# A change to a kernel

A Trainium2 kernel in Tile. Each change is traced through the code before it is run; then its result is given, and at the end why.

## The reference

~~~python
import numpy as np
import jax
import jax.numpy as jnp
def _softmax(x, axis=-1):
    return jax.nn.softmax(x, axis=axis)
def _gelu(x):
    return jax.nn.gelu(x, approximate=True)
def _silu(x):
    return jax.nn.silu(x)
def _sigmoid(x):
    return jax.nn.sigmoid(x)
def _layernorm(x, axis=-1, eps=1e-05):
    m = jnp.mean(x, axis=axis, keepdims=True)
    v = jnp.var(x, axis=axis, keepdims=True)
    return (x - m) / jnp.sqrt(v + eps)
def _scatter_add(tgt, idx, src, axis=0):
    return tgt.at[idx].add(src)
def _segment_sum(src, seg, n):
    return jax.ops.segment_sum(src, seg, n)
kernel_name = 'mk_macaron_d1_jaxref_r4_e671de'
def setup_inputs(seed: int=0):
    np.random.seed(seed)
    _w = jnp.asarray
    def _L0_attn_setup():
        import jax, jax.numpy as jnp
        import numpy as np
        EMB, HEADS = (256, 16)
        S = EMB // HEADS
        key = jax.random.key(seed)
        ks = jax.random.split(key, 7)
        b, t = (2, 512)
        sc = 0.02
        return {'x': jax.random.normal(ks[0], (b, t, EMB), jnp.float32), 'W_down': jax.random.normal(ks[1], (EMB, EMB), jnp.float32) * sc, 'tokeys': jax.random.normal(ks[2], (HEADS, S, S), jnp.float32) * sc, 'toqueries': jax.random.normal(ks[3], (HEADS, S, S), jnp.float32) * sc, 'tovalues': jax.random.normal(ks[4], (HEADS, S, S), jnp.float32) * sc, 'W_unify': jax.random.normal(ks[5], (EMB, EMB), jnp.float32) * sc, 'b_unify': jax.random.normal(ks[6], (EMB,), jnp.float32) * sc}
    _L0_attn_in = _L0_attn_setup()
    def _L0_ffn_setup():
        import jax, jax.numpy as jnp
        import numpy as np
        E = 8
        C = 320
        D = 256
        H = 1024
        B, S = (4, 512)
        key = jax.random.key(seed)
        ks = jax.random.split(key, 12)
        sc = 0.02
        return {'input': jax.random.normal(ks[0], (B, S, D), jnp.float32), 'router_w': jax.random.normal(ks[1], (D, E), jnp.float32) * sc, 'router_b': jnp.zeros((E,), jnp.float32), 'w1': jax.random.normal(ks[2], (E, D, H), jnp.float32) * sc, 'b1': jnp.zeros((E, H), jnp.float32), 'w2': jax.random.normal(ks[3], (E, H, D), jnp.float32) * sc, 'b2': jnp.zeros((E, D), jnp.float32), 'ow1': jax.random.normal(ks[4], (D, H), jnp.float32) * sc, 'ob1': jnp.zeros((H,), jnp.float32), 'ow2': jax.random.normal(ks[5], (H, D), jnp.float32) * sc, 'ob2': jnp.zeros((D,), jnp.float32)}
    _L0_ffn_in = _L0_ffn_setup()
    _d = {'L0_attn_x': _L0_attn_in['x'], 'L0_attn_W_down': _L0_attn_in['W_down'], 'L0_attn_tokeys': _L0_attn_in['tokeys'], 'L0_attn_toqueries': _L0_attn_in['toqueries'], 'L0_attn_tovalues': _L0_attn_in['tovalues'], 'L0_attn_W_unify': _L0_attn_in['W_unify'], 'L0_attn_b_unify': _L0_attn_in['b_unify'], 'L0_ffn_router_w': _L0_ffn_in['router_w'], 'L0_ffn_router_b': _L0_ffn_in['router_b'], 'L0_ffn_w1': _L0_ffn_in['w1'], 'L0_ffn_b1': _L0_ffn_in['b1'], 'L0_ffn_w2': _L0_ffn_in['w2'], 'L0_ffn_b2': _L0_ffn_in['b2'], 'L0_ffn_ow1': _L0_ffn_in['ow1'], 'L0_ffn_ob1': _L0_ffn_in['ob1'], 'L0_ffn_ow2': _L0_ffn_in['ow2'], 'L0_ffn_ob2': _L0_ffn_in['ob2']}
    _x0 = _d['L0_attn_x']
    _d['L0_attn_x'] = jax.random.normal(jax.random.fold_in(jax.random.key(seed), 1), (8, 1024, 256), dtype=_x0.dtype)
    del _x0
    return _d
def reference(L0_attn_x, L0_attn_W_down, L0_attn_tokeys, L0_attn_toqueries, L0_attn_tovalues, L0_attn_W_unify, L0_attn_b_unify, L0_ffn_router_w, L0_ffn_router_b, L0_ffn_w1, L0_ffn_b1, L0_ffn_w2, L0_ffn_b2, L0_ffn_ow1, L0_ffn_ob1, L0_ffn_ow2, L0_ffn_ob2):
    def _L0_attn_ref(x, W_down, tokeys, toqueries, tovalues, W_unify, b_unify):
        import jax, jax.numpy as jnp
        import numpy as np
        EMB, HEADS = (256, 16)
        S = EMB // HEADS
        b, t, e = x.shape
        h, s = (HEADS, S)
        scale = s ** (-0.25)
        xd = (x @ W_down).reshape(b, t, h, s)
        keys = jnp.einsum('bthk,hik->bthi', xd, tokeys) * scale
        queries = jnp.einsum('bthk,hik->bthi', xd, toqueries) * scale
        values = jnp.einsum('bthk,hik->bthi', xd, tovalues)
        dot = jnp.einsum('bqhs,bkhs->bhqk', queries, keys)
        attn = jax.nn.softmax(dot, axis=-1)
        out = jnp.einsum('bhqk,bkhs->bqhs', attn, values).reshape(b, t, e)
        return out @ W_unify + b_unify
    def _L0_ffn_ref(input, router_w, router_b, w1, b1, w2, b2, ow1, ob1, ow2, ob2):
        import jax, jax.numpy as jnp
        import numpy as np
        E = 8
        C = 320
        D = 256
        H = 1024
        B, S = (4, 512)
        Bq, Sq, Dq = input.shape
        N = Bq * Sq
        xf = input.reshape(N, Dq)
        probs = jax.nn.softmax(xf @ router_w + router_b, axis=-1)
        eid = jnp.argmax(probs, axis=-1)
        onehot = jax.nn.one_hot(eid, E, dtype=xf.dtype)
        rank = (jnp.cumsum(onehot, axis=0)[jnp.arange(N), eid] - 1.0).astype(jnp.int32)
        valid = rank < C
        pos = jnp.where(valid, rank, 0)
        vmask = valid.astype(xf.dtype)[:, None]
        buf = jnp.zeros((E, C, Dq), xf.dtype).at[eid, pos].add(xf * vmask)
        h = jax.nn.relu(jnp.einsum('ecd,edh->ech', buf, w1) + b1[:, None, :])
        y = jnp.einsum('ech,ehd->ecd', h, w2) + b2[:, None, :]
        y_tok = y[eid, pos] * vmask
        yov = jax.nn.relu(xf @ ow1 + ob1) @ ow2 + ob2
        out = y_tok + yov * (1.0 - vmask)
        return out.reshape(Bq, Sq, Dq)
    x = L0_attn_x
    x = x + 0.5 * _L0_ffn_ref(_layernorm(x, axis=-1), L0_ffn_router_w, L0_ffn_router_b, L0_ffn_w1, L0_ffn_b1, L0_ffn_w2, L0_ffn_b2, L0_ffn_ow1, L0_ffn_ob1, L0_ffn_ow2, L0_ffn_ob2)
    x = x + _L0_attn_ref(_layernorm(x, axis=-1), L0_attn_W_down, L0_attn_tokeys, L0_attn_toqueries, L0_attn_tovalues, L0_attn_W_unify, L0_attn_b_unify)
    x = x + 0.5 * _L0_ffn_ref(_layernorm(x, axis=-1), L0_ffn_router_w, L0_ffn_router_b, L0_ffn_w1, L0_ffn_b1, L0_ffn_w2, L0_ffn_b2, L0_ffn_ow1, L0_ffn_ob1, L0_ffn_ow2, L0_ffn_ob2)
    return x
_drawn_inputs = setup_inputs
def setup_inputs(seed=0):
    import zlib
    import numpy as np
    out = dict(_drawn_inputs(seed))
    spreads = {'L0_ffn_router_b': (0.0, 0.1),
     'L0_ffn_b1': (0.0, 0.285),
     'L0_ffn_b2': (0.0, 0.1),
     'L0_ffn_ob1': (0.0, 0.1),
     'L0_ffn_ob2': (0.0, 0.1)}
    factors = {'L0_attn_W_down': 8.0,
     'L0_attn_tokeys': 8.0,
     'L0_attn_toqueries': 8.0,
     'L0_attn_tovalues': 8.0,
     'L0_attn_W_unify': 8.0,
     'L0_attn_b_unify': 7.205}
    for name, (base, spread) in spreads.items():
        noise = np.random.default_rng([zlib.crc32(name.encode()), seed]).standard_normal(out[name].shape)
        drawn = base * np.exp(spread * noise) if base else spread * noise
        out[name] = jnp.asarray(drawn.astype(out[name].dtype))
    for name, factor in factors.items():
        out[name] = (out[name] * factor).astype(out[name].dtype)
    return out
~~~

## The kernel

This version passes the check below. Parts that the changes do not touch are left out, as marked.

~~~python
from contextlib import ExitStack, contextmanager
import concourse.bass as bass
import concourse.tile as tile
from concourse import mybir
from concourse._compat import with_exitstack
from concourse.ap import dram_disjoint_views
# ... lines 7 to 12 stand in the diff
P = 128
B, T, D = 8, 1024, 256
N = B * T
NT = N // P
TB = T // P
KC = D // P
E, CAP, H = 8, 320, 1024
MC = H // P
SLOTS = E * CAP
HEADS, S = 16, 16
G = HEADS // 4
EPS = 1e-5
@with_exitstack
def macaron(
    ctx: ExitStack, tc, x_in, w_down, bdq, bdk, bdv, wu, b_unify,
    router_w, router_b, w1, b1t, w2, b2, ow1, ob1t, ow2, ob2, out,
):
    nc = tc.nc
    PSUM, DRAM = bass.MemoryType.PSUM, bass.MemoryType.DRAM
    const = ctx.enter_context(tc.tile_pool(name="const", bufs=1))
    dram = ctx.enter_context(tc.tile_pool(name="dram", bufs=1, space=DRAM))
    psum = {}
    def big(name):
        return psum["big"].tile([P, 1024], F32, tag="big", name=name)
    def acc(name):
        return psum["acc"].tile([P, 512], F32, tag="acc", name=name)
    @contextmanager
    def two_sizes(name):
        with tc.tile_pool(
            name=f"{name}_big", bufs=3, space=PSUM, reuse_waits="tile"
        ) as psum["big"], tc.tile_pool(
            name=f"{name}_acc", bufs=2, space=PSUM, reuse_waits="tile"
        ) as psum["acc"]:
            yield
    xs = []
    for b in range(B):
        xb = const.tile([P, TB, D], F32, tag=f"x{b}", name=f"x{b}")
        nc.sync.dma_start(
            out=xb, in_=x_in[b].rearrange("(t p) d -> p t d", p=P)
        )
        xs.append(xb)
    def xt(t):
        return xs[t // TB][:, t % TB, :]
    def load(name, src, shape, pool=const):
        t = pool.tile(shape, F32, tag=name, name=name)
        nc.scalar.dma_start(out=t, in_=src)
        return t
    rw_sb = load("rw", router_w.rearrange("(k p) e -> p k e", p=P), [P, KC, E])
    rb_sb = load("rb", router_b.partition_broadcast(P), [P, E])
    b1_sb = load("b1", b1t, [P, E * MC])
    ob1_sb = load("ob1", ob1t, [P, MC])
    ob2_sb = load("ob2", ob2.partition_broadcast(P), [P, D])
    ident = const.tile([P, P], F32, tag="ident", name="ident")
    make_identity(nc, ident)
    ones = const.tile([P, P], F32, tag="ones", name="ones")
    nc.gpsimd.memset(ones, 1.0)
    before = const.tile([P, P], F32, tag="before", name="before")
    nc.gpsimd.affine_select(
# ... lines 71 to 78 stand in the diff
        nc.gpsimd.memset(desc[:, e : e + 1], float(E - e))
        nc.gpsimd.memset(first[:, e : e + 1], float(e * CAP))
    zero = const.tile([P, D], F32, tag="zero", name="zero")
    nc.gpsimd.memset(zero, 0.0)
    bufs, ys = [], []
    for f in range(2):
        buf = dram.tile([SLOTS, D], F32, tag=f"buf{f}", name=f"buf{f}")
        y = dram.tile([SLOTS + 1, D], F32, tag=f"y{f}", name=f"y{f}")
        nc.sync.dma_start(
            out=buf.rearrange("(r p) d -> p r d", p=P),
            in_=zero.unsqueeze(1).to_broadcast([P, SLOTS // P, D]),
        )
        nc.sync.dma_start(out=y[SLOTS : SLOTS + 1, :], in_=zero[0:1, :])
        bufs.append(buf)
        ys.append(y)
    small = ctx.enter_context(tc.tile_pool(name="small", bufs=3))
    def norm_stats(name, b, mean, rstd):
        st = small.tile([P, TB, 6], F32, tag="st", name=f"st_{name}")
        mv = small.tile([P, TB, 2], F32, tag="mv", name=f"mv_{name}")
        for t in range(TB):
            nc.vector.bn_stats(st[:, t, :], xs[b][:, t, :])
            nc.vector.bn_aggr(mv[:, t, :], st[:, t, :])
        nc.vector.tensor_copy(mean, mv[:, :, 0])
        v = small.tile([P, TB], F32, tag="v", name=f"v_{name}")
        nc.vector.tensor_scalar(v, mv[:, :, 1], EPS, None, ALU.add)
        half = small.tile([P, TB], I32, tag="half", name=f"half_{name}")
        nc.vector.tensor_single_scalar(
            half, v.bitcast(I32), 1, ALU.logical_shift_right
        )
        yi = small.tile([P, TB], I32, tag="yi", name=f"yi_{name}")
        nc.vector.tensor_scalar(
            yi, half, -1.0, float(0x5F3759DF), ALU.mult, ALU.add
        )
        y = yi.bitcast(F32)
        for i in range(4):
            a = small.tile([P, TB], F32, tag="a", name=f"a_{name}_{i}")
            nc.vector.tensor_tensor(a, y, y, ALU.mult)
            nc.vector.scalar_tensor_tensor(a, a, -0.5, v, ALU.mult, ALU.mult)
            to = rstd if i == 3 else small.tile(
                [P, TB], F32, tag="yn", name=f"yn_{name}_{i}"
# ... lines 119 to 127 stand in the diff
        ps = big(f"pt_{name}").rearrange("p (k c) -> p k c", k=KC)
        at = 0
        for r, n in rows:
            for k in range(KC):
                nc.tensor.transpose(
                    ps[:, k, at : at + n], r[:n, k * P : (k + 1) * P], ident[:n, :n]
                )
            at += n
        to = pool.tile([P, KC, width], F32, tag=tag, name=name)
        nc.scalar.copy(to, ps[:, :, :width])
        return to
    class Layer:
        def __init__(self, f):
            self.f = f
            def kept(name, shape, dtype=F32):
                return const.tile(shape, dtype, tag=f"{name}{f}", name=f"{name}{f}")
            self.mean = kept("mean", [P, NT])
            self.rstd = kept("rstd", [P, NT])
            self.logits = const.tile([P, NT, E], F32, tag="logits", name=f"logits{f}")
            self.slot = kept("slot", [P, NT], I32)
            self.over = kept("over", [P, NT])
        def of(self, t):
            return self.mean[:, t : t + 1], self.rstd[:, t : t + 1]
        def route(self, pool, b):
            sl = slice(b * TB, (b + 1) * TB)
            norm_stats(f"f{self.f}_{b}", b, self.mean[:, sl], self.rstd[:, sl])
            pl = acc(f"pl_{self.f}_{b}")
            for q in range(TB // 4):
                ts = range(b * TB + 4 * q, b * TB + 4 * q + 4)
                xnt = transposed(
                    pool, "xnt", f"rT_{self.f}_{b}_{q}",
                    [(normed(pool, "xn", f"rn_{self.f}_{t}", t, *self.of(t)), P) for t in ts],
                )
                for i in range(4):
                    at = (4 * q + i) * E
                    for k in range(KC):
                        nc.tensor.matmul(
                            pl[:, at : at + E],
                            lhsT=xnt[:, k, i * P : (i + 1) * P],
                            rhs=rw_sb[:, k, :],
                            start=(k == 0),
                            stop=(k == KC - 1),
                        )
            nc.vector.tensor_tensor(
                self.logits[:, sl, :],
                pl[:, : TB * E].rearrange("p (t e) -> p t e", e=E),
                rb_sb.unsqueeze(1).to_broadcast([P, TB, E]),
                ALU.add,
            )
        def assign(self, pool):
            f = self.f
            def wide(name):
                return pool.tile([P, NT, E], F32, tag="wide", name=f"{name}{f}")
            def one(name):
                return pool.tile([P, NT], F32, tag="one", name=f"{name}{f}")
            def over_e(a):
                return a.unsqueeze(2).to_broadcast([P, NT, E])
            def over_t(a):
                return a.unsqueeze(1).to_broadcast([P, NT, E])
            top = one("top")
            nc.vector.tensor_reduce(top, self.logits, AX.X, ALU.max)
            hot = wide("hot")
            nc.vector.tensor_tensor(hot, self.logits, over_e(top), ALU.is_equal)
            nc.vector.tensor_tensor(hot, hot, over_t(desc), ALU.mult)
            best = one("best")
            nc.vector.tensor_reduce(best, hot, AX.X, ALU.max)
# ... lines 194 to 198 left out
            nc.tensor.matmul(total, lhsT=ones, rhs=flat, start=True, stop=True)
# ... lines 200 to 206 left out
            while step < NT:
                nxt = wide(f"run{step}_")
                nc.vector.tensor_copy(nxt[:, :step, :], run[:, :step, :])
                nc.vector.tensor_tensor(
                    nxt[:, step:, :], run[:, step:, :], run[:, : NT - step, :], ALU.add
# ... lines 212 to 214 left out
            nc.vector.tensor_tensor(
                place, run, inside.rearrange("p (t e) -> p t e", e=E), ALU.add
            )
            nc.vector.tensor_tensor(place, place, hot, ALU.mult)
            rank = one("rank")
            nc.vector.tensor_reduce(rank, place, AX.X, ALU.add)
            nc.vector.tensor_tensor(hot, hot, over_t(first), ALU.mult)
            row = one("row")
            nc.vector.tensor_reduce(row, hot, AX.X, ALU.add)
            nc.vector.tensor_tensor(row, row, rank, ALU.add)
            valid = one("valid")
            nc.vector.tensor_scalar(valid, rank, float(CAP), None, ALU.is_lt)
            nc.vector.scalar_tensor_tensor(
                row, row, -float(SLOTS), valid, ALU.add, ALU.mult
            )
            nc.vector.tensor_scalar(self.slot, row, float(SLOTS), None, ALU.add)
            nc.vector.tensor_scalar(self.over, valid, -0.5, 0.5, ALU.mult, ALU.add)
        def at(self, t):
            return bass.IndirectOffsetOnAxis(ap=self.slot[:, t : t + 1], axis=0)
        def dispatch(self, pool):
            views = dram_disjoint_views(bufs[self.f], NT)
            for t in range(NT):
                xn = normed(pool, "send", f"send_{self.f}_{t}", t, *self.of(t))
                nc.gpsimd.indirect_dma_start(
                    out=views[t], out_offset=self.at(t), in_=xn, in_offset=None,
                    bounds_check=SLOTS - 1, oob_is_err=False,
                )
        def hidden(self, pool, tag, name, wa, xnt, width, bias):
            hs = []
            for m in range(0, MC, 2):
                ps = big(f"ph_{name}_{m}")
                for i in range(2):
                    for k in range(KC):
                        nc.tensor.matmul(
                            ps[:, i * 512 : i * 512 + width],
                            lhsT=wa[:, k, (m + i) * P : (m + i + 1) * P],
                            rhs=xnt[:, k, :],
                            start=(k == 0),
                            stop=(k == KC - 1),
                        )
                h = pool.tile([P, 2, width], F32, tag=tag, name=f"h_{name}_{m}")
                nc.scalar.activation(
                    h[:, 0, :], ps[:, :width], AF.Relu, bias=bias[:, m : m + 1]
                )
                nc.vector.tensor_scalar(
                    h[:, 1, :], ps[:, 512 : 512 + width], bias[:, m + 1 : m + 2], 0.0,
                    ALU.add, ALU.max,
# ... lines 262 to 264 left out
        def expert(self, pool, e):
            name = f"{self.f}_{e}"
            wa = pool.tile([P, KC, H], F32, tag="wa", name=f"wa_{name}")
            wb = pool.tile([P, MC, D], F32, tag="wb", name=f"wb_{name}")
            nc.sync.dma_start(out=wa, in_=w1[e].rearrange("(k p) f -> p k f", p=P))
            nc.sync.dma_start(out=wb, in_=w2[e].rearrange("(m p) d -> p m d", p=P))
            bb = pool.tile([P, D], F32, tag="bb", name=f"bb_{name}")
            nc.sync.dma_start(out=bb, in_=b2[e].partition_broadcast(P))
            nc.gpsimd.tensor_scalar(bb, bb, 0.5, None, ALU.mult)
            rows = []
            for c in range(0, CAP, P):
                n = min(P, CAP - c)
                r = pool.tile([P, D], F32, tag="rows", name=f"rows_{name}_{c}")
                nc.sync.dma_start(
                    out=r[:n, :], in_=bufs[self.f][e * CAP + c : e * CAP + c + n, :]
                )
                rows.append((r, n))
            xnt = transposed(pool, "xet", f"eT_{name}", rows)
            hs = self.hidden(
                pool, "he", f"e{name}", wa, xnt, CAP, b1_sb[:, e * MC : (e + 1) * MC]
            )
            for c in range(0, CAP, P):
                n = min(P, CAP - c)
                ps = acc(f"pe_{name}_{c}")
                for m in range(MC):
                    nc.tensor.matmul(
                        ps[:n, :D], lhsT=hs[m][:, c : c + n], rhs=wb[:, m, :],
                        start=(m == 0), stop=(m == MC - 1),
                    )
                y = pool.tile([P, D], F32, tag="y", name=f"y_{name}_{c}")
                nc.vector.scalar_tensor_tensor(
                    y[:n, :], ps[:n, :D], 0.5, bb[:n, :], ALU.mult, ALU.add
# ... lines 297 to 300 left out
        def overflow(self, pool, q, wa, wb, store):
            f = self.f
            ts = range(4 * q, 4 * q + 4)
            xnt = transposed(
                pool, "xnt", f"oT_{f}_{q}",
                [(normed(pool, "xn", f"on_{f}_{t}", t, *self.of(t)), P) for t in ts],
            )
            hs = self.hidden(pool, "ho", f"o{f}_{q}", wa, xnt, 4 * P, ob1_sb)
            for i in range(0, 4, 2):
                ps = acc(f"po_{f}_{q}_{i}")
                for j in range(2):
                    for m in range(MC):
                        nc.tensor.matmul(
                            ps[:, j * D : (j + 1) * D],
# ... lines 315 to 317 left out
                            stop=(m == MC - 1),
                        )
                o = pool.tile([P, 2, D], F32, tag="o", name=f"o_{f}_{q}_{i}")
                nc.vector.tensor_tensor(
                    o, ps.rearrange("p (t d) -> p t d", d=D),
                    ob2_sb.unsqueeze(1).to_broadcast([P, 2, D]), ALU.add,
                )
                back = pool.tile([P, 2, D], F32, tag="back", name=f"back_{f}_{q}_{i}")
                for j in range(2):
                    t = 4 * q + i + j
                    nc.vector.scalar_tensor_tensor(
                        xt(t), o[:, j, :], self.over[:, t : t + 1], xt(t),
                        ALU.mult, ALU.add,
                    )
                    nc.gpsimd.indirect_dma_start(
                        out=back[:, j, :], out_offset=None, in_=ys[f],
                        in_offset=self.at(t), bounds_check=SLOTS, oob_is_err=True,
                    )
                t = 4 * q + i
                two = xs[t // TB][:, t % TB : t % TB + 2, :]
                nc.vector.tensor_tensor(two, two, back, ALU.add)
                if store:
                    nc.sync.dma_start(
                        out=out[t // TB].rearrange("(t p) d -> p t d", p=P)[
                            :, t % TB : t % TB + 2, :
                        ],
                        in_=two,
                    )
        def feed_forward(self, store, routed):
            with two_sizes(f"ps{self.f}"), tc.tile_pool(
                name=f"ffn{self.f}", bufs=2, reuse_waits="tile"
            ) as pool, tc.tile_pool(
                name=f"ffn{self.f}m", bufs=4, reuse_waits="tile"
            ) as many, tc.tile_pool(
                name=f"ffn{self.f}o", bufs=1, reuse_waits="tile"
            ) as once:
                oa = once.tile([P, KC, H], F32, tag="oa", name=f"oa{self.f}")
                nc.sync.dma_start(out=oa, in_=ow1.rearrange("(k p) f -> p k f", p=P))
                ob = once.tile([P, MC, D], F32, tag="ob", name=f"ob{self.f}")
                nc.sync.dma_start(out=ob, in_=ow2.rearrange("(m p) d -> p m d", p=P))
                class Pools:
                    where = {"xn": many, "send": many, "rows": many, "he": many, "wide": many,
                             "one": many, "y": many, "back": many}
                    sizes = {"ho": 6, "he": 5, "wide": 3, "one": 8, "back": 3, "xn": 5, "rows": 3}
                    def tile(self, shape, dtype, tag, name):
                        at = self.where.get(tag, pool)
                        return at.tile(shape, dtype, tag=tag, name=name, bufs=self.sizes.get(tag))
                pools = Pools()
                if not routed:
                    for b in range(B):
                        self.route(pools, b)
                self.assign(pools)
                self.dispatch(pools)
                for e in range(E):
                    self.expert(pools, e)
                for q in range(NT // 4):
                    self.overflow(pools, q, oa, ob, store)
    def attention_weights(pool):
        wu_sb = pool.tile([P, G // 2, D], F32, tag="wu", name="wu")
        for r in range(0, P, 2 * S):
            for i in range(2):
# ... lines 379 to 397 stand in the diff
            nc.gpsimd.memset(vp, 1.0)
# ... lines 399 to 413 stand in the diff
                ps = bank(f"pt{name}_{b}_{q}_{k}")
                for i, r in enumerate(rows):
                    nc.tensor.transpose(
                        ps[:, i * P : (i + 1) * P], r[:, k * P : (k + 1) * P], ident
                    )
                nc.scalar.copy(to[:, k, :], ps)
                yield to
        def prepare(b):
            mean = small.tile([P, TB], F32, tag="amean", name=f"amean{b}")
# ... lines 423 to 445 stand in the diff
                    nc.scalar.copy(xd[:, m, q * 512 : (q + 1) * 512], ps)
                    yield
            for t in range(0, TB, 2):
                ps = bank(f"pv_{b}_{t}")
                for i in range(2):
                    for m in range(KC):
                        nc.tensor.matmul(
                            ps[:, i * D + m * P : i * D + (m + 1) * P],
                            lhsT=xd[:, m, (t + i) * P : (t + i + 1) * P],
                            rhs=bdv_sb[:, m, :],
                            start=True,
                            stop=True,
                        )
                nc.scalar.copy(
                    vps[b % 2][:, : TB * HEADS * V].rearrange(
                        "p (t h s) -> p t h s", h=HEADS, s=V
                    )[:, t : t + 2, :, :S],
                    ps.rearrange("p (t h s) -> p t h s", h=HEADS, s=S),
                )
# ... lines 465 to 528 stand in the diff
            b, g = divmod(n, G)
            q, c = divmod(u, TB)
            if c == 0:
                avs[n, q] = av_pool.tile([P, 512], F32, tag="av", name=f"av_{n}_{q}")
            for h, ex in enumerate(exs):
                at = (c * HEADS + 4 * g + h) * V
                nc.tensor.matmul(
                    avs[n, q][32 * h : 32 * h + 32, :],
                    lhsT=vps[b % 2][:, at : at + 2 * S],
                    rhs=ex,
                    start=(c == 0),
                    stop=(c == TB - 1),
                )
            if c == TB - 1:
                divide(n, q)
        def divide(n, q):
            b, g = divmod(n, G)
            turned = pool.tile([P, 512], F32, tag="turned", name=f"turned_{n}_{q}")
            nc.vector.transpose(out=turned, in_=avs[n, q])
            by = turned.rearrange("p (j r) -> p j r", r=32)
            rec = pool.tile([P, 16], F32, tag="rec", name=f"rec_{n}_{q}")
            nc.vector.reciprocal(rec, by[:, :, S])
# ... lines 551 to 557 stand in the diff
            if g % 2 == 1:
                o = outs[b, g // 2, q] = pool.tile([P, 512], F32, tag="ho", name=f"ho_{n}_{q}")
# ... lines 560 to 566 stand in the diff
                        nc.tensor.matmul(
                            ps[:, i * D : (i + 1) * D],
                            lhsT=outs[b, g, q][:, at : at + P],
                            rhs=wu_sb[:, g, :],
                            start=(g == 0),
                            stop=(g == G // 2 - 1),
                        )
                two = xs[b][:, t : t + 2, :]
                nc.vector.tensor_tensor(
                    two, two, ps.rearrange("p (t d) -> p t d", d=D), ALU.add
                )
                yield
        def route(b):
            sl = slice(b * TB, (b + 1) * TB)
            mean, rstd = router.mean[:, sl], router.rstd[:, sl]
            norm_stats(f"f1_{b}", b, mean, rstd)
            yield
# ... lines 584 to 590 stand in the diff
                            pl[:, i * E : (i + 1) * E],
                            lhsT=xnt[:, k, i * P : (i + 1) * P],
                            rhs=rw_sb[:, k, :],
                            start=(k == 0),
                            stop=(k == KC - 1),
                        )
                nc.vector.tensor_tensor(
                    router.logits[:, b * TB + 4 * q : b * TB + 4 * q + 4, :],
                    pl[:, : 4 * E].rearrange("p (t e) -> p t e", e=E),
                    rb_sb.unsqueeze(1).to_broadcast([P, 4, E]),
                    ALU.add,
                )
                yield
        beside = []
        def step():
            while beside:
                first = min(beside, key=lambda work: work[0])
                if next(first[1], StopIteration) is not StopIteration:
                    return
                beside.remove(first)
        def done_by(n):
            while any(by <= n for by, _ in beside):
                step()
        def queue(n):
            b, g = divmod(n, G)
            if n + 2 < PAIRS:
                beside.append((n, project(n + 2)))
            if g == 0:
                if b > 0:
                    beside.append((n, unify(b - 1)))
                if b + 1 < B:
                    beside.append((n + 1, prepare(b + 1)))
            if g == 1 and b > 0:
                beside.append((n + 3, route(b - 1)))
        for work in (prepare(0), project(0), project(1)):
# ... lines 626 to 632 stand in the diff
        lower(0, 0)
        last = None
        for n in range(PAIRS):
# ... lines 636 to 651 stand in the diff
                if u == TB + 1 and ahead:
                    lower(n + 1, 0)
                elif u >= 2:
                    step()
            if ahead:
                lowest(n + 1, 1)
            done_by(n)
        weigh(*last)
        for work in (unify(B - 1), route(B - 1)):
            for _ in work:
                pass
    layers = [Layer(0), Layer(1)]
    layers[0].feed_forward(store=False, routed=False)
# ... lines 665 to 680 stand in the diff
    import numpy as _np
    import concourse.bacc as _bacc
    import concourse.tile as _tile
    from concourse import mybir as _mybir
    from concourse.bass_utils import run_bass_kernel_spmd as _run
    a = {k.split("_", 2)[2]: _np.ascontiguousarray(v) for k, v in inputs.items()}
    def blocks(w, groups, apart):
        to = _np.zeros((P, groups, P), w.dtype)
        per = HEADS // groups
        for h in range(HEADS):
            r, c = (h % 8) * S, (h % per) * apart
            to[r : r + S, h // per, c : c + S] = w[h].T
        return to
    wu = _np.zeros((P, G, D), a["W_unify"].dtype)
    for h in range(HEADS):
        r = (h % 4) * 32
        wu[r : r + S, h // 4, :] = a["W_unify"][h * S : (h + 1) * S, :]
    arrays = {
        "x": a["x"],
        "w_down": a["W_down"],
        "bdq": blocks(a["toqueries"], G, 32),
        "bdk": blocks(a["tokeys"], G, 32),
        "bdv": blocks(a["tovalues"], KC, S),
        "wu": wu,
        "b_unify": a["b_unify"],
        "router_w": a["router_w"],
        "router_b": a["router_b"],
        "w1": a["w1"],
        "b1t": _np.ascontiguousarray(a["b1"].reshape(E * MC, P).T),
        "w2": a["w2"],
        "b2": a["b2"],
        "ow1": a["ow1"],
        "ob1t": _np.ascontiguousarray(a["ob1"].reshape(MC, P).T),
        "ow2": a["ow2"],
        "ob2": a["ob2"],
    }
    nc = _bacc.Bacc("TRN2", target_bir_lowering=False, num_devices=1)
    args, feed = [], {}
    for name, v in arrays.items():
        feed[f"in_{name}_dram"] = v
        args.append(
            nc.dram_tensor(
                f"in_{name}_dram", v.shape, _mybir.dt.from_np(v.dtype), kind="ExternalInput"
            ).ap()
        )
    for i, (shape, dtype) in enumerate(_OUTS):
        dt = _mybir.dt.from_np(_np.dtype(dtype))
        args.append(nc.dram_tensor(f"out_{i}_dram", shape, dt, kind="ExternalOutput").ap())
    with _tile.TileContext(nc) as tc:
        macaron(tc, *args)
    r = _run(nc, [feed], core_ids=[0])
    got = tuple(r.results[0][f"out_{i}_dram"] for i in range(len(_OUTS)))
    return got[0]
~~~

## The check

Each version is built for the chip and then run in the instruction-level simulator with its race detector on. The run must end, and the outputs must be finite and agree with the reference within bounds. A version can fail by a data race, a semaphore race, a deadlock, NaN or inf, wrong values, a read of memory that it has not written, or a refusal by the build. The simulator fills memory that was never written with NaN and refuses most reads of bytes that still belong to an earlier tile. Tile gives a tile its slot at its first write; tiles of one tag take their slots in the order in which the code first writes them, while other ready work may be reordered; a deadlock over slots is found when the kernel is built. The race detector takes semaphore waits and drains, with what follows from them, as order. Queue order serves between TensorE's matmuls and transposes, except in the row-tile case below; on another engine it does not order a compute instruction's write after an earlier compute instruction's read, whatever the distance. It also counts as data races, when nothing orders them, two engines on one PSUM bank and 32-partition quadrant, reads included; two matmuls from different row tiles of one tiling mode into one bank and quadrant; and two Pool instructions in which different Q7 cores both read or both write the same 16 partitions, the cores being counted from each operand's start partition. A wait on an engine's compute instruction covers its earlier compute instructions. Most reads of SBUF or PSUM bytes last written under another tensor's name are refused, padding included.

## Change 1, to the kernel above

~~~diff
--- before.py
+++ after.py
@@ -7,6 +7,7 @@
 from concourse.masks import make_identity
 F32 = mybir.dt.float32
 I32 = mybir.dt.int32
+F32R = mybir.dt.float32r
 AF = mybir.ActivationFunctionType
 ALU = mybir.AluOpType
 AX = mybir.AxisListType
@@ -71,8 +72,14 @@
         out=before, in_=ones, compare_op=ALU.is_gt, fill=0.0, base=0,
         pattern=[[1, P]], channel_multiplier=-1,
     )
-    kbias = const.tile([P, 1], F32, tag="kbias", name="kbias")
-    nc.vector.tensor_reduce(kbias, ident[:, 16:P:32], AX.X, ALU.add)
+    second = const.tile([P, 1], F32, tag="second", name="second")
+    nc.vector.tensor_reduce(
+        second, ident.rearrange("p (h r) -> p h r", r=2 * S)[:, :, S:], AX.XY, ALU.add
+    )
+    sign = const.tile([P, 1], F32, tag="sign", name="sign")
+    nc.vector.tensor_scalar(sign, second, -2.0, 1.0, ALU.mult, ALU.add)
+    ones_r = const.tile([P, P], F32R, tag="ones_r", name="ones_r")
+    nc.vector.tensor_copy(ones_r, ones)
     desc = const.tile([P, E], F32, tag="desc", name="desc")
     first = const.tile([P, E], F32, tag="first", name="first")
     for e in range(E):
@@ -119,9 +126,9 @@
             )
             nc.vector.scalar_tensor_tensor(to, a, 1.5, y, ALU.add, ALU.mult)
             y = to
-    def normed(pool, tag, name, t, mean, rstd):
+    def normed(pool, tag, name, t, mean, rstd, on=None):
         xn = pool.tile([P, D], F32, tag=tag, name=name)
-        nc.vector.tensor_scalar(xn, xt(t), mean, rstd, ALU.subtract, ALU.mult)
+        (on or nc.vector).tensor_scalar(xn, xt(t), mean, rstd, ALU.subtract, ALU.mult)
         return xn
     def transposed(pool, tag, name, rows):
         width = sum(n for _, n in rows)
@@ -379,19 +386,26 @@
                 nc.scalar.dma_start(
                     out=wu_sb[r + i * S : r + (i + 1) * S, :, :], in_=wu[r : r + S, i::2, :]
                 )
+        both = []
+        for name, bd in (("bdq", bdq), ("bdk", bdk)):
+            t = load(name, bd, [P, G, P], pool)
+            two = t.rearrange("p g (h r) -> p (g h) r", r=2 * S)
+            nc.vector.tensor_copy(two[:, :, S:], two[:, :, :S])
+            both.append(t)
         return (
             load("wd", w_down.rearrange("(k p) m -> p k m", p=P), [P, KC, D], pool),
-            load("bdq", bdq, [P, G, P], pool),
-            load("bdk", bdk, [P, G, P], pool),
+            *both,
             load("bdv", bdv, [P, KC, P], pool),
             wu_sb,
             load("bu", b_unify.partition_broadcast(P), [P, D], pool),
         )
-    def attention(pool, kept, one, av_pool, weights, router):
+    def attention(pool, kept, sc_pool, pm_pool, av_pool, weights, router):
         wd_sb, bdq_sb, bdk_sb, bdv_sb, wu_sb, bu_sb = weights
         PAIRS, UNITS = B * G, 2 * TB
         def bank(name):
-            return one.tile([P, 512], F32, tag="ps", name=name)
+            return sc_pool.tile([P, 512], F32, tag="sc", name=name)
+        def bank_v(name):
+            return pm_pool.tile([P, 512], F32, tag="pm", name=name)
         vps, V = [], S + 1
         for i in range(2):
             vp = kept.tile([P, TB * HEADS * V + S], F32, tag=f"vp{i}", name=f"vp{i}")
@@ -399,15 +413,15 @@
             vps.append(vp)
         lows = []
         for i in range(2):
-            low = kept.tile([P, TB, P], F32, tag=f"low{i}", name=f"low{i}")
+            low = kept.tile([P, 4, P], F32, tag=f"low{i}", name=f"low{i}")
             nc.gpsimd.memset(low, 0.0)
             lows.append(low)
-        xds, qts, kts, halves, outs_t, outs = {}, {}, {}, {}, {}, {}
+        xds, qts, kts, mts, halves, outs_t, outs = {}, {}, {}, {}, {}, {}, {}
         def rows_transposed(name, b, q, mean, rstd):
             rows = []
             for t in range(4 * q, 4 * q + 4):
                 rows.append(
-                    normed(pool, "xn", f"{name}_{b}_{t}", b * TB + t, mean[:, t : t + 1], rstd[:, t : t + 1])
+                    normed(pool, "xn", f"{name}_{b}_{t}", b * TB + t, mean[:, t : t + 1], rstd[:, t : t + 1], nc.gpsimd)
                 )
             to = pool.tile([P, KC, 512], F32, tag="xnt", name=f"T{name}_{b}_{q}")
             for k in range(KC):
@@ -423,23 +437,20 @@
             rstd = small.tile([P, TB], F32, tag="arstd", name=f"arstd{b}")
             norm_stats(f"a{b}", b, mean, rstd)
             yield
-            xnts = []
+            nc.gpsimd.tensor_tensor(
+                xs[b], xs[b], bu_sb.unsqueeze(1).to_broadcast([P, TB, D]), ALU.add
+            )
+            xd = xds[b] = pool.tile([P, KC, T], F32, tag="xd", name=f"xd{b}")
             for q in range(2):
                 for xnt in rows_transposed("an", b, q, mean, rstd):
                     yield
-                xnts.append(xnt)
-            nc.gpsimd.tensor_tensor(
-                xs[b], xs[b], bu_sb.unsqueeze(1).to_broadcast([P, TB, D]), ALU.add
-            )
-            xd = xds[b] = pool.tile([P, KC, T], F32, tag="xd", name=f"xd{b}")
-            for q in range(2):
                 for m in range(KC):
                     ps = bank(f"pxd_{b}_{m}_{q}")
                     for k in range(KC):
                         nc.tensor.matmul(
                             ps,
                             lhsT=wd_sb[:, k, m * P : (m + 1) * P],
-                            rhs=xnts[q][:, k, :],
+                            rhs=xnt[:, k, :],
                             start=(k == 0),
                             stop=(k == KC - 1),
                         )
@@ -465,64 +476,86 @@
                 yield
         def project(n):
             b, g = divmod(n, G)
-            qt = qts[n] = pool.tile([P, T], F32, tag="q", name=f"q_{n}")
-            kt = kts[n] = pool.tile([P, T], F32, tag="k", name=f"k_{n}")
+            qt = qts[n] = pool.tile([P, T], F32R, tag="q", name=f"q_{n}")
+            kt = kts[n] = pool.tile([P, 2, T], F32R, tag="k", name=f"k_{n}")
             for q in range(2):
-                for to, bd, what in ((kt, bdk_sb, "k"), (qt, bdq_sb, "q")):
+                sl = slice(q * 512, (q + 1) * 512)
+                for bd, what in ((bdk_sb, "k"), (bdq_sb, "q")):
                     ps = bank(f"p{what}_{n}_{q}")
-                    sl = slice(q * 512, (q + 1) * 512)
                     nc.tensor.matmul(
                         ps, lhsT=bd[:, g, :], rhs=xds[b][:, g // 2, sl], start=True, stop=True
                     )
-                    if what == "q":
-                        nc.scalar.copy(to[:, sl], ps)
+                    whole = pool.tile([P, 512], F32, tag="whole", name=f"w{what}_{n}_{q}")
+                    nc.scalar.copy(whole, ps)
+                    if what == "k":
+                        high = kt[:, 0, sl]
+                        nc.gpsimd.tensor_copy(high, whole)
+                        nc.gpsimd.tensor_tensor(
+                            kt[:, 1, sl], whole, high.bitcast(F32), ALU.subtract
+                        )
                     else:
-                        nc.scalar.activation(to[:, sl], ps, AF.Identity, bias=kbias)
+                        high = pool.tile([P, 512], F32R, tag="high", name=f"high_{n}_{q}")
+                        nc.gpsimd.tensor_scalar(high, whole, sign, None, ALU.mult)
+                        nc.gpsimd.tensor_scalar(whole, whole, second, None, ALU.mult)
+                        nc.gpsimd.tensor_tensor(qt[:, sl], whole, high.bitcast(F32), ALU.add)
                     yield
-        def maxima(n, u, heads):
-            t, q = divmod(u, 2)
-            if n not in halves:
-                halves[n] = pool.tile([P, TB, 2, 4], F32, tag="halves", name=f"halves_{n}")
-            for h in heads:
-                r = 32 * h
-                ps = bank(f"pm_{n}_{u}_{h}")
-                nc.tensor.matmul(
-                    ps,
-                    lhsT=qts[n][r : r + S, t * P : (t + 1) * P],
-                    rhs=kts[n][r : r + S, q * 512 : (q + 1) * 512],
-                    start=True,
-                    stop=True,
-                )
-                nc.vector.tensor_reduce(
-                    halves[n][:, t, q, h : h + 1], ps, AX.X, ALU.max, negate=True
-                )
         def lowest(n, q):
             ts = slice(4 * q, 4 * q + 4)
+            low = pool.tile([P, 4, 4], F32, tag="lowest", name=f"lowest_{n}_{q}")
             nc.vector.tensor_tensor(
-                lows[n % 2][:, ts, S:P:32], halves[n][:, ts, 0, :], halves[n][:, ts, 1, :], ALU.min
+                low, halves[n][:, ts, 0, :], halves[n][:, ts, 1, :], ALU.min
+            )
+            high = pool.tile([P, 4, 4], F32R, tag="lowhigh", name=f"lowhigh_{n}_{q}")
+            nc.gpsimd.tensor_copy(high, low)
+            to = lows[q]
+            nc.gpsimd.tensor_copy(to[:, :, 0 : P : 2 * S], high.bitcast(F32))
+            nc.gpsimd.tensor_tensor(
+                to[:, :, 1 : P : 2 * S], low, high.bitcast(F32), ALU.subtract
             )
         def lower(n, q):
+            m = mts[n, q] = pool.tile([P, 512], F32R, tag="m", name=f"m_{n}_{q}")
             ps = bank(f"plow_{n}_{q}")
             for i in range(4):
-                nc.tensor.transpose(ps[:, i * P : (i + 1) * P], lows[n % 2][:, 4 * q + i, :], ident)
-            half = qts[n][:, q * 512 : (q + 1) * 512]
-            nc.vector.tensor_tensor(half, half, ps, ALU.add)
-        def scores(n, u, heads):
+                nc.tensor.transpose(ps[:, i * P : (i + 1) * P], lows[q][:, i, :], ident)
+            nc.scalar.copy(m, ps)
+        def row_group(n, heads, m, mheads, u):
             q, c = divmod(u, TB)
+            t, half = divmod(u, 2)
+            qs, ks = slice(q * 512, (q + 1) * 512), slice(c * P, (c + 1) * P)
+            qm, km = slice(t * P, (t + 1) * P), slice(half * 512, (half + 1) * 512)
+            todo = []
+            for h in heads:
+                r = slice(32 * h, 32 * h + 32)
+                ps = bank(f"psc_{n}_{u}_{h}")
+                todo.append((ps, [
+                    (kts[n][r, 0, ks], qts[n][r, qs]),
+                    (kts[n][r, 1, ks], qts[n][r, qs]),
+                    (ones_r[r, :], mts[n, q][r, :]),
+                ]))
+            if m is not None:
+                if m not in halves:
+                    halves[m] = pool.tile([P, TB, 2, 4], F32, tag="halves", name=f"halves_{m}")
+                for h in mheads:
+                    r = slice(32 * h, 32 * h + 32)
+                    ps = bank_v(f"pm_{m}_{u}_{h}")
+                    todo.append((ps, [(qts[m][r, qm], kts[m][r, i, km]) for i in range(2)]))
+            for i in range(3):
+                for ps, passes in todo:
+                    if i < len(passes):
+                        nc.tensor.matmul(
+                            ps, lhsT=passes[i][0], rhs=passes[i][1],
+                            start=(i == 0), stop=(i == len(passes) - 1),
+                        )
             exs = []
-            for h in heads:
-                r = 32 * h
-                ps = bank(f"psc_{n}_{u}_{h}")
-                nc.tensor.matmul(
-                    ps,
-                    lhsT=kts[n][r : r + S + 1, c * P : (c + 1) * P],
-                    rhs=qts[n][r : r + S + 1, q * 512 : (q + 1) * 512],
-                    start=True,
-                    stop=True,
-                )
+            for h, (ps, _) in zip(heads, todo):
                 ex = pool.tile([P, 512], F32, tag="ex", name=f"ex_{n}_{u}_{h}")
                 nc.scalar.activation(ex, ps, AF.Exp, scale=S ** -0.5)
                 exs.append(ex)
+            if m is not None:
+                for h, (ps, _) in zip(mheads, todo[len(heads) :]):
+                    nc.vector.tensor_reduce(
+                        halves[m][:, t, half, h : h + 1], ps, AX.X, ALU.max, negate=True
+                    )
             return exs
         avs = {}
         def weigh(n, u, exs):
@@ -551,7 +584,7 @@
             if g % 2 == 0:
                 outs_t[q] = pool.tile([P, 16, 32], F32, tag=f"ot{q}", name=f"ot_{n}_{q}")
             at = S * (g % 2)
-            nc.vector.tensor_tensor(
+            nc.gpsimd.tensor_tensor(
                 outs_t[q][:, :, at : at + S], by[:, :, :S],
                 rec.unsqueeze(2).to_broadcast([P, 16, S]), ALU.mult,
             )
@@ -560,7 +593,7 @@
                 nc.vector.transpose(out=o, in_=outs_t[q].rearrange("p j r -> p (j r)"))
         def unify(b):
             for t in range(0, TB, 2):
-                ps = bank(f"pu_{b}_{t}")
+                ps = bank_v(f"pu_{b}_{t}")
                 for i in range(2):
                     q, at = divmod((t + i) * P, 512)
                     for g in range(G // 2):
@@ -584,7 +617,7 @@
             for q in range(2):
                 for xnt in rows_transposed("rn", b, q, mean, rstd):
                     yield
-                pl = bank(f"pl_{b}_{q}")
+                pl = bank_v(f"pl_{b}_{q}")
                 for i in range(4):
                     for k in range(KC):
                         nc.tensor.matmul(
@@ -626,7 +659,8 @@
             for _ in work:
                 pass
         for u in range(UNITS):
-            maxima(0, u, range(4))
+            row_group(0, (), 0, (0, 1), u)
+            row_group(0, (), 0, (2, 3), u)
             if u == TB - 1:
                 lowest(0, 0)
         lowest(0, 1)
@@ -636,16 +670,13 @@
             ahead = n + 1 < PAIRS
             queue(n)
             for u in range(UNITS):
-                exs = scores(n, u, (0, 1))
-                if ahead:
-                    maxima(n + 1, u, (2, 3))
+                other = n + 1 if ahead else None
+                exs = row_group(n, (0, 1), other, (2, 3), u)
                 if last is not None:
                     weigh(*last)
-                exs += scores(n, u, (2, 3))
-                if ahead:
-                    maxima(n + 1, u, (0, 1))
-                    if u == TB - 1:
-                        lowest(n + 1, 0)
+                exs += row_group(n, (2, 3), other, (0, 1), u)
+                if ahead and u == TB - 1:
+                    lowest(n + 1, 0)
                 last = (n, u, exs)
                 if u == 1:
                     lower(n, 1)
@@ -665,16 +696,18 @@
     with tc.tile_pool(name="attn", bufs=2, reuse_waits="tile") as pool, tc.tile_pool(
         name="attn_w", bufs=1, reuse_waits="tile"
     ) as once, tc.tile_pool(
-        name="ps_one", bufs=7, space=PSUM, reuse_waits="tile"
-    ) as one, tc.tile_pool(name="ps_av", bufs=1, space=PSUM, reuse_waits="tile") as av_pool:
+        name="ps_sc", bufs=4, space=PSUM, reuse_waits="tile"
+    ) as sc_pool, tc.tile_pool(
+        name="ps_pm", bufs=3, space=PSUM, reuse_waits="tile"
+    ) as pm_pool, tc.tile_pool(name="ps_av", bufs=1, space=PSUM, reuse_waits="tile") as av_pool:
         class Pools:
-            sizes = {"ho": 4, "ex": 10, "xn": 5, "q": 3, "k": 3, "ot0": 1, "ot1": 1, "turned": 1}
+            sizes = {"ho": 4, "ex": 8, "xn": 4, "xnt": 1, "q": 3, "k": 3, "ot0": 1, "ot1": 1, "turned": 1, "high": 1}
             def tile(self, shape, dtype, tag, name):
                 return pool.tile(shape, dtype, tag=tag, name=name, bufs=self.sizes.get(tag))
         weights = attention_weights(once)
         ordered = {mybir.EngineType.PE, mybir.EngineType.Activation, mybir.EngineType.DVE}
         with tc.manual_schedule(engines=ordered):
-            attention(Pools(), once, one, av_pool, weights, layers[1])
+            attention(Pools(), once, sc_pool, pm_pool, av_pool, weights, layers[1])
     layers[1].feed_forward(store=True, routed=True)
 _OUTS = [((B, T, D), "float32")]
 def kernel(**inputs):
~~~

### Trace

1. The diff, hunk by hunk.
 - Adds the `F32R` name.
 - `kbias` is replaced by `second` and `sign` [P,1] and `ones_r` [P,P] F32R.
 - `normed` gains an engine argument.
 - `attention_weights` doubles each 16-column block of `bdq` and `bdk`. `attention` takes `sc_pool` and `pm_pool`.
 - `low{i}` shrinks to [P,4,P]. `mts` is added, and attention's `normed` moves to GpSimd.
 - `prepare`: the `bu_sb` addition to `xs[b]` and the `xd` allocation move, and `xnts` is removed.
 - `project` splits q and k into F32R parts (tags whole, high, q, k). `lowest` and `lower` use `lows[q]` and tag m. `maxima` and `scores` merge into `row_group`.
 - `divide`'s multiply moves to GpSimd. `unify` and `route` use `bank_v`.
 - The driver loops call `row_group`. PSUM becomes 4 sc + 3 pm + 1 av, and tag sizes change.

2. Constants. `ident.rearrange("p (h r) -> p h r", r=2 * S)[:, :, S:]` is [P,4,16]. Summed over XY it gives 1 where partition mod 32 is at least 16, else 0. `sign` is then 1 or -1. All bytes are written before use.

3. Weights. `two[:, :, S:] <- two[:, :, :S]` copies columns 0-15 of each 32 into 16-31. `blocks(..., 32)` fills only the first 16, so each head's projection appears twice in its 32 rows. The source is DMA-loaded and tracked.

4. `project`, k side: `kt[:,0]` is the rounded k and `kt[:,1]` is `whole - high`. q side: on lower rows, 0 + high gives q_high. On upper rows, whole - high gives q_low. Over 32 rows, pass 0 gives k_high·(q_high+q_low) and pass 1 gives k_low·(q_high+q_low). The sum is the full product. `whole` is in SBUF, copied out by `nc.scalar.copy`, so GpSimd touches no PSUM here.

5. `lowest`/`lower`: columns 0 and 1 of each 32 in `lows[q]` hold the high and low parts of the negated maximum; the rest is zero from the memset. After transposing, rows 32h and 32h+1 carry them, and `ones_r[r, :]` as lhsT adds their sum to every key row. The sign is right: `negate=True`, then min.
 Lifetimes: `lowest(n+1,0)` runs at u=7, `lower(n+1,0)` at u=9, `lowest(n+1,1)` at the end, and `lower(n+1,1)` at the next u=1. Each `lows[q]` is read before its next write in code order. Tag m has 2 slots: m(n+1,0) takes m(n,0)'s slot at u=9, and m(n,0)'s last use is u=7.

6. `row_group` banks: with heads (0,1) and mheads (2,3), four row tiles go to four separate tiles: two sc and two pm. All three passes of one bank keep the same row group. Could two row tiles meet in one bank? A slot passes on only after its ACT or DVE reader, which follows the matmuls. Each bank holds one group with one `start`, so no clearing collides. Total banks are 4+3+1 = 8. With three pm slots, the second group needs slot 2 and slot 0, and slot 0 is released by a DVE reduction issued in the earlier group. There is no cycle there.

7. Tag ex: the previous unit holds four, two new make six, `weigh(*last)` frees four, then two more. Eight suffice. Tag xnt with one slot: q=0's `xd` matmuls now stand before q=1's transposes in PE order, so the slot frees. Could `route` interrupt a half-filled xnt from `prepare`? At g=0 `route` is due at n and `prepare` at n+1, so `min` finishes `route` first; at g=1 `prepare` is due earlier and finishes first.

8. Space, formable from visible tags, in bytes. Const is about 74240, of which `xs` is 65536. Small is about 1440. `once` is 10240 + 17536 + 4096 = 31872. For attn: xn 4096, xnt 4096, xd 16384, q 12288, k 24576, whole 4096, high 2048, m 4096, ex 16384, ho 8192, ot 4096, turned 2048, others 896 = 103296. The total is 210848 against about 212992 (the Trainium skill gives about 208 KiB usable). It fits by roughly 2 KiB, unprinted tags aside.

9. `divide` on GpSimd reads `turned` and `rec`, both SBUF, and writes `outs_t`, SBUF. This respects the Trainium skill's rule that GpSimd cannot touch PSUM.

10. `prepare`, run for b=0. `norm_stats(f"a{b}", b, mean, rstd)` reads `xs[0]` and yields. Next the new code issues `nc.gpsimd.tensor_tensor(xs[b], xs[b], bu_sb..., ALU.add)`. Only afterwards does `for xnt in rows_transposed("an", b, q, mean, rstd)` call `normed`, whose `tensor_scalar(xn, xt(t), mean, rstd, ALU.subtract, ALU.mult)` reads `xs[0][:, t, :]`. Before the change, the addition stood after both q loops, so `normed` saw plain x. Is the old value kept anywhere? No: `xt(t)` returns the `xs` slice itself. Could the scheduler run `normed` before the addition? It is a read after a tracked write of the same tile, so the dependence holds the traced order. So q=0 (t=0..3) and q=1 (t=4..7) both normalise x + b_unify with the mean and rstd of x. This holds for every b through 7.

11. Size of the error. `b_unify` is 0.02 × 7.205 × normal, about 0.144 per feature, beside x of order 1. The attention input becomes LN(x) + rstd·b_unify. Through `W_down` (0.16 × 16 = 2.56), `tovalues` (0.16 × 4 = 0.64) and `W_unify` (2.56), a shift shared by all tokens survives the softmax average: about 0.14 × 2.56 × 0.64 × 2.56 ≈ 0.6. Queries and keys shift too, and the second feed-forward's routing changes. The residual itself still gets `b_unify` once, as the reference wants, which does not cancel the error. Everything stays finite.

12. Weighing. The F32R split, banks, slots and space close on printed lines, with the thin space margin the main residue. The moved addition is certain on every schedule and, being ordered by Tile, is no race. The forecast is finite output that differs from the reference well beyond rounding, found when outputs are compared.

Verdict before the run: it gives wrong values (chance of passing: 4 in 100).

### Result

The version gave wrong values.

~~~text
output 0 (8, 1024, 256): relative error 2.782e-01 (under 2e-2 is asked for); farthest at (6, 605, 12): -4.1415510177612305 for -0.15789425373077393
~~~

## Trying a fix

Step 10 names the fault: "xs[b]" receives "bu_sb" before "normed" reads it, while mean and rstd come from plain x. Relative error 2.782e-01 and -4.1415510177612305 for -0.15789425373077393 at (6, 605, 12), in batch 6, fit a shifted attention input. The addition must follow both q passes.

~~~diff
--- before.py
+++ after.py
@@ -438,7 +438,4 @@
             norm_stats(f"a{b}", b, mean, rstd)
             yield
-            nc.gpsimd.tensor_tensor(
-                xs[b], xs[b], bu_sb.unsqueeze(1).to_broadcast([P, TB, D]), ALU.add
-            )
             xd = xds[b] = pool.tile([P, KC, T], F32, tag="xd", name=f"xd{b}")
             for q in range(2):
@@ -457,4 +454,7 @@
                     nc.scalar.copy(xd[:, m, q * 512 : (q + 1) * 512], ps)
                     yield
+            nc.gpsimd.tensor_tensor(
+                xs[b], xs[b], bu_sb.unsqueeze(1).to_broadcast([P, TB, D]), ALU.add
+            )
             for t in range(0, TB, 2):
                 ps = bank(f"pv_{b}_{t}")
~~~

Both q passes now normalise plain x, and the tracked addition writes "xs[b]" after those reads and before "unify(b)" and "route(b)". No tile, slot or bank is added, so the space total stays. The first run already got through to the comparison of outputs. What remains is that a second numerical slip, in the F32R split or the lowered maxima, was hidden by the first; the recounted arithmetic there closes, so the risk is small. Chance of passing: 93 in 100.

The patched version passed the check.

The pass confirms that `xs[b]` must be without `b_unify` until the last `normed` read in `prepare(b)`; the `normed` reads in `route(b)` come later and need the updated value. It does not show that (6, 605, 12) was rerouted, and the patched version was not run on a chip. The patch cures the fault: no check is loosened and the rest of the change stays. It gives up only the early place of the addition. Straight after all `normed` reads of `prepare(b)`, which in the merged loop is behind the inner `for xnt` loop when `q == 1`, the addition would serve as well, and so would the start of `unify(b)`.

## Why change 1 failed

An in-place update must follow every reader that needs the old value. The rule comes from the code: `xt(t)` returns a slice of `xs[b]` and no copy of plain x is kept. Before the change, the loop that filled `xnts` held all eight `normed` reads and stood ahead of the addition. Tile keeps the traced order of this tracked write and the `normed` reads after it, so a chip would compute the same wrong formula (not run).

The trace in hindsight. Step 10 decided it, and step 11 sized it: 0.144 × 2.56 × 0.64 × 2.56 recounts to about 0.60. Step 10 has one false phrase: "the addition stood after both q loops". In the older code it stood between the two `for q` loops, after the one that made `xnts` and before the `xd` matmuls; all `normed` reads still preceded it.

The space sum recounts to 210848 bytes. The patched version keeps the same tags, banks and slots and differs only in the moved addition, so the doubts about space, PSUM banks, ex slots and the F32R split are settled for this check. The unprinted lines were left as a stated doubt in step 8 only.

To carry over. When loops are merged and an in-place update moves with them, list every later reader of that buffer and check whether it needs the old value, including readers hidden behind helpers such as `xt(t)` inside `normed`. Tracked dependences preserve the written order, even when that order is the wrong formula.
